# A change to a kernel

A Trainium2 kernel in raw Bass. Each change is traced through the code before it is run; then its result is given, and at the end why.

## The inputs

The reference program's inputs, by name, type and shape:

~~~text
x: float32 [2, 512, 128]
cond_1024: float32 [2, 128]
L0_cond_wi: float32 [128, 128]
L0_cond_ni: float32 [128]
L0_cond_wf: float32 [128, 128]
L0_cond_nf: float32 [128]
L0_cond_wg: float32 [128, 128]
L0_cond_ng: float32 [128]
L0_cond_wo: float32 [128, 128]
L0_cond_no_: float32 [128]
L0_cond_gn: float32 [128]
L0_cond_wm1: float32 [1024, 128]
L0_cond_nm1: float32 [128]
L0_cond_wm2: float32 [128, 512]
L0_cond_nm2: float32 [512]
L0_cond_wa0: float32 [128, 128]
L0_cond_na0: float32 [128]
L0_cond_wa1: float32 [1152, 128]
L0_cond_na1: float32 [128]
L0_cond_wa2: float32 [128, 576]
L0_cond_na2: float32 [576]
L0_cond_wa3: float32 [768, 128]
L0_cond_ba3: float32 [768]
L0_cond_na3: float32 [128]
L0_cond_wr: float32 [768]
L0_cond_wa4: float32 [768, 768]
L0_cond_ba4: float32 [768]
L0_cond_na4: float32 [768]
L1_cond_Wqkv: float32 [128, 384]
L1_cond_Wproj: float32 [128, 128]
L1_cond_bproj: float32 [128]
L1_cond_W1: float32 [128, 512]
L1_cond_b1: float32 [512]
L1_cond_W2: float32 [512, 128]
L1_cond_b2: float32 [128]
L1_cond_g1: float32 [128]
L1_cond_be1: float32 [128]
L1_cond_g2: float32 [128]
L1_cond_be2: float32 [128]
L1_cond_Wada: float32 [128, 768]
L1_cond_bada: float32 [768]
~~~

## The kernel

This version passes the check below. Parts that the changes do not touch are left out, as marked.

~~~python
from contextlib import ExitStack
import numpy as np
import concourse.bass as bass
import concourse.mybir as mybir
FP32 = mybir.dt.float32
BF16 = mybir.dt.bfloat16
ALU = mybir.AluOpType
ACT = mybir.ActivationFunctionType
AX = mybir.AxisListType
P = 128
B = 2
L = 512
D = 128
NT = L // P
H = 16
HD = D // H
MLP = 4 * D
ADA = 576
ADAC = -(-ADA // P)
OUT6 = 6 * D
OC = OUT6 // P
MAGIC = 12582912.0
CLIP = 1e-5
BF16_ONES = 1.0 + 2.0 ** -9 - 2.0 ** -16
BIG = -1e30
def _spans(*items):
    at, out = 0, {}
    for name, width in items:
        out[name] = (at, at + width)
        at += width
    return out, at
CW, CW_N = _spans(("wa0", D), ("wa1", 2 * ADA), ("wa2", ADAC * D), ("wa3", OUT6))
MW, MW_N = _spans(("wi", D), ("wf", D), ("wg", D), ("wo", D), ("wm1", 2 * MLP), ("wm2", MLP))
LW, LW_N = _spans(("Wada", OUT6), ("Wqkv", 3 * D), ("Wproj", D), ("W1", MLP), ("W2", MLP), ("Wqk0", 2 * D))
CR, CR_N = _spans(("c", D), ("na0", D), ("na1", D), ("na2", ADAC * P), ("na3", D), ("ba3", OUT6),
                  ("wr", OUT6), ("na4", OUT6), ("sel", 2 * P))
BR, BR_N = _spans(("ni", D), ("nf", D), ("ng", D), ("gn", D), ("no", D), ("nm1", D), ("nm2", MLP),
                  ("ba4", OUT6), ("bproj", D), ("b2", D))
CC, CC_N = _spans(("cT", B), ("g", 2), ("be", 2), ("b1", 4), ("bada", 4))
R1, R1_N = _spans(("bgate", 2 * D))
KC, KC_N = _spans(("ident", P), ("pickLo", P), ("pickHi", P), ("maskQlo", P), ("maskQhi", P // 2),
# ... lines 42 to 44 left out
MAIN = ["wi", "wf", "wg", "wo", "wm1", "wm2"]
WCOL = {n: i for i, n in enumerate(["wa0", "wa1", "wa2", "wa3", "wi", "wf", "wg", "wo", "wm1", "wm2", "wa4"])}
WCOUNT = {"wa0": D * D, "wa1": 2 * ADA * D, "wa2": D * ADA, "wa3": OUT6 * D, "wi": D * D, "wf": D * D,
          "wg": D * D, "wo": D * D, "wm1": 2 * MLP * D, "wm2": D * MLP, "wa4": OUT6 * OUT6}
Q_PART = [0, 0, 0, 1, 2, 1]
K_PART = [1, 2, 0, 0, 0, 1]
SROWS = HD * len(Q_PART)
XROWS = SROWS + 3
ROWS = P // 2
HG = 4
NG = H // HG
HH = H // 2
PICKED = 2
HP = 2 * PICKED
QK_SCALE = (HD ** -0.5, 1.0)
S_ITEMS = [(0, 0, 2), (0, 2, 2), (1, 0, 2), (1, 2, 2)] + [(qt, j, 1) for qt in (2, 3) for j in (0, 2, 1, 3)]
N_GROUPS = B * NG
def _rotation():
    order = []
    for n in range(N_GROUPS + 1):
        for i in range(len(S_ITEMS)):
            if n < N_GROUPS:
                order.append((n, i))
            if i == 2 and n >= 1:
                order.append((n - 1, "maxima"))
    return {what: k for k, what in enumerate(order)}
NUMBER = _rotation()
S_BANKS = (4, 5, 7)
ATT_BANKS = (7, 2)
PROJ_BANKS = (4, 3)
XHAT_BANKS = (5, 6)
W1_BANKS = ((7, 4, 5, 0), (2, 3, 0, 2))
W2_BANKS = (1, 4)
E_OLD = {1: 3, 4: 4}
E_NEW = {7: 0, 9: 1, 11: 2}
PV_AT = {5: 0, 6: 1, 7: 3, 10: 2}
PV_SLOTS = {0: 2, 1: 4, 3: 4, 2: 5}
SEMAPHORES = [
    "atT_pe", "atT_ready", "at_pe", "attn_ready", "biased", "c_gate", "c_mean", "c_mm", "c_q", "c_root", "c_row",
    "c_scale", "c_ssq", "c_tr", "c_xq", "consts_set", "dq4_pe", "dve_seq", "fT_pe", "fT_ready", "g_ready",
    "gate_pe", "gated", "gelu_ready", "h_ready", "half_ready", "hrow_pe", "inv_ready", "ld_bcast", "ld_col",
    "ld_const", "ld_l1", "ld_mainw", "ld_rows", "ld_x", "ln_root", "ln_var", "low_ready", "m_dq", "m_mean", "m_mm",
    "m_q", "m_q_act", "m_root", "m_ssq", "m_tr", "m_xq", "main_magic", "main_ready", "main_rounded", "masks_ready",
    "minv_ready", "mod_copied", "mod_pe", "mod_ready", "mx_ready", "niT_pe", "ni_ready", "nm_ready", "o_ready",
    "p_ready", "par_ready", "part0", "part1", "part2", "pr_pe", "prod_ready", "pv_pe", "pv_ready", "qk_pe",
    "rest_ready", "picks_init", "picks_ready", "picked_pe", "picked_act", "picked_dve", "s_pe", "s_used", "sg_ready", "sig_ready", "silu_c", "st_pe", "stack_init", "stored", "ug_ready",
    "uhT_pe", "uh_raw", "uh_ready", "uh_ready_act", "v_ones", "v_pe", "v_ready", "w1_pe", "w2_pe", "w4_magic",
    "w4_rounded", "wm1_pe", "wm2_pe", "wsum_ready", "wtot_pe", "x2_ready", "xh_ready", "xh_ready_dve", "xhatT_pe",
    "xhat_ready", "xmT_ready", "y_ready",
]
def build(nc, x, cond_w, wa4, cond_rows, main_w, l1_w, bcast_rows, cols, rows1, consts, out):
    with ExitStack() as ctx:
        def allocator(stack):
            return lambda name, shape, dt=FP32: stack.enter_context(nc.sbuf_tensor(name, shape, dt))
        ps = ctx.enter_context(nc.psum_tensor("ps", [P, 8 * 512], FP32))
        def bank(i, n=1):
            return ps[:, i * 512:(i + n) * 512]
        sb = allocator(ctx)
# ... lines 103 to 107 left out
        lw = sb("lw", [P, LW_N])
        ccol = sb("ccol", [P, CC_N])
        row1 = sb("row1", [1, R1_N])
        xs = sb("xs", [P, B * NT, D])
        xhat = sb("xhat", [P, B * NT, D])
        bnst = sb("bnst", [P, B * NT, 6])
        bnmv = sb("bnmv", [P, B * NT, 2])
        veps = sb("veps", [P, B * NT])
        rstd = sb("rstd", [P, B * NT])
        scT = sb("scT", [P, B])
        modc = sb("modc", [P, 4, B])
        gcol = sb("gcol", [P, 2, B])
        scol = sb("scol", [P, 2, B])
        wproj_g = sb("wproj_g", [P, B, D])
        bproj_g = sb("bproj_g", [P, B, D])
        w2_g = sb("w2_g", [P, B, MLP])
        b2_g = sb("b2_g", [P, B, D])
        xmT = [sb(f"xmT{b}", [P, L]) for b in range(B)]
        QS = [sb(f"QS{b}", [P, HH, L], BF16) for b in range(B)]
        KS = [sb(f"KS{b}", [P, HH, L], BF16) for b in range(B)]
# ... lines 128 to 174 left out
        mx = [lt(f"mx{b}", [P, NT, D]) for b in range(B)]
        u3 = [lt(f"u3{b}", [P, 3, NT, D]) for b in range(B)]
# ... lines 177 to 180 left out
        orow = [lt(f"orow{b}", [P, NT, D]) for b in range(B)]
# ... lines 182 to 187 left out
        PT = [sb("PT0", [P, 5, 1024])]
# ... lines 189 to 193 left out
        S = {n: ctx.enter_context(nc.semaphore(n)) for n in SEMAPHORES}
        ld_cw = [ctx.enter_context(nc.semaphore(f"ld_cw{i}")) for i in range(4)]
        q_stacked, k_stacked, nm_stacked = ([ctx.enter_context(nc.semaphore(f"{n}_stacked{i}")) for i in range(2)]
                                            for n in ("q", "k", "nm"))
        ld_w4 = [ctx.enter_context(nc.semaphore(f"ld_w4{i}")) for i in range(2)]
        ident = k_f[:, slice(*KC["ident"])]
        ident_b = k_b[:, slice(*KC["ident"])]
        def k_of(name, rows):
            return k_b[rows, slice(*KC[name])]
        def half_rows(j, n=ROWS):
            first = j // 2 * ROWS
            return slice(first, first + n)
        def slot_head(g, j):
            return g * 2 + j % 2
        def tok(t, n=D):
            return slice(t * n, (t + 1) * n)
        def tiles(b):
            return slice(b * NT, (b + 1) * NT)
        def over_tiles(v):
            return v.unsqueeze(1).to_broadcast([P, NT, v.shape[-1]])
        def brow_of(name):
            return brow[:, slice(*BR[name])]
        def crow_of(name, n=None):
            a, z = CR[name]
            return crow[:, a:z if n is None else a + n]
        def par_of(b, i):
            return over_tiles(par[:, b, i * D:(i + 1) * D])
        def cs_of(k, i, j=1):
            return cs[:, k, i:i + j]
        def mean_of(name, p=P):
            return wmean[0:p, WCOL[name]:WCOL[name] + 1]
        def weights(name, c=None):
            a, z = (CW if name in CW else MW)[name]
            n = {"wa2": D, "wm2": D}.get(name, z - a)
            return (cwq if name in CW else mwq)[:, a + (c or 0) * n:a + (c or 0) * n + n]
        COND = [(D, 1, "na0", "wa0", D, 0), (D, 1, "na1", "wa1", 2 * ADA, 1), (ADA, ADAC, "na2", "wa2", D, 0),
                (D, 1, "na3", "wa3", OUT6, 1), (OUT6, OC, "na4", "wa4", OUT6, 0)]
        RMS = 5
        block = ctx.enter_context(nc.Block())
        def stack_parts(queue, b, i, wanted=range(3)):
            stack, parts, done = ((QS[b], Q_PART, q_stacked[b]), (KS[b], K_PART, k_stacked[b]))[i]
            skip = HP if b == 0 else 0
            for want in wanted:
                queue.wait_ge((S["part0"], S["part1"], S["part2"])[want], 2 * b + i + 1)
                for slot in [s for s, p in enumerate(parts) if p == want]:
                    for half in range(2):
                        first = half * ROWS + slot * HD
                        queue.dma_start(stack[first:first + HD, skip:, :],
                                        part[b][i][want][half * ROWS + skip * HD:(half + 1) * ROWS, :]
                                        ).then_inc(done, 16)
        @block.sync
        def _(sp):
            sp.dma_start(crow[:, :], cond_rows).then_inc(S["ld_rows"], 16)
            for i, name in enumerate(("wa0", "wa1", "wa2", "wa3")):
                sp.dma_start(cw[:, slice(*CW[name])], cond_w[:, slice(*CW[name])]).then_inc(ld_cw[i], 16)
                if i == 0:
                    sp.dma_start(k_f[:, :], consts).then_inc(S["ld_const"], 16)
                    sp.dma_start(ccol[:, :], cols).then_inc(S["ld_col"], 16)
            sp.dma_start(xs[:, :, :], x.rearrange("p (t d) -> p t d", d=D)).then_inc(S["ld_x"], 16)
            half = OC // 2
            for i in range(2):
                sp.dma_start(w4[:, half * i:half * (i + 1), :],
                             wa4[:, half * i * OUT6:half * (i + 1) * OUT6].rearrange("p (c n) -> p c n", n=OUT6)
                             ).then_inc(ld_w4[i], 16)
            sp.dma_start(mw[:, :], main_w).then_inc(S["ld_mainw"], 16)
            sp.dma_start(brow[:, :], bcast_rows.to_broadcast([P, BR_N])).then_inc(S["ld_bcast"], 16)
            sp.dma_start(row1[:, :], rows1).then_inc(S["ld_l1"], 16)
            sp.dma_start(lw[:, :], l1_w).then_inc(S["ld_l1"], 16)
            sp.wait_ge(S["stack_init"], B)
            stack_parts(sp, 0, 0)
# ... lines 264 to 272 left out
            for b in range(B):
                sp.wait_ge(S["y_ready"], b + 1)
                sp.dma_start(out[:, b * NT * D:(b + 1) * NT * D].rearrange("p (t d) -> p t d", d=D),
                             xs[:, tiles(b), :]).then_inc(S["stored"], 16)
            sp.wait_ge(S["stored"], 16 * B)
        @block.gpsimd
        def _(pool):
            nc.gpsimd.memset(ones[:, :], 1.0).then_inc(S["consts_set"], 1)
            nc.gpsimd.memset(mhalf[:, :], -0.5).then_inc(S["consts_set"], 1)
            nc.gpsimd.memset(cu[:, :], 0.0).then_inc(S["consts_set"], 1)
            for b in range(B):
                nc.gpsimd.memset(KS[b][:, :, :].bitcast(FP32), BF16_ONES).then_inc(S["stack_init"], 1)
            pool.wait_ge(S["consts_set"], 3)
            def root(r, v):
                return nc.gpsimd.tensor_tensor(r, v, mhalf[0:v.shape[0], 0:v.shape[-1]], ALU.pow)
            def low(dst, src, name):
                c = WCOL[name]
                nc.gpsimd.tensor_scalar(dst, src, whalf[:, 1, c:c + 1], None, ALU.is_lt).then_inc(S["low_ready"], 1)
            def c_root(n, k):
                pool.wait_ge(S["c_mean"], n + 1)
                root(cs_of(k, 2), cs_of(k, 1)).then_inc(S["c_root"], 1)
            c_root(0, 0)
            nc.gpsimd.memset(picks[:, :, :, :, :].bitcast(FP32), 0.0).then_inc(S["picks_init"], 1)
            c_root(1, 1)
            pool.wait_ge(S["half_ready"], 2)
            for name in ("wa2", "wa3"):
                a, z = CW[name]
                low(cwq[:, a:z], cw[:, a:z], name)
            c_root(2, 2)
            c_root(3, 3)
            pool.wait_ge(S["half_ready"], 3)
            for c in W4_STEPS:
                low(w4q[:, c, :], w4[:, c, :], "wa4")
            c_root(4, RMS)
            c_root(5, 4)
            for b in range(B):
                pool.wait_ge(S["ln_var"], b + 1)
                root(rstd[:, tiles(b)], veps[:, tiles(b)]).then_inc(S["ln_root"], 1)
            for b in range(B):
                pool.wait_ge(S["mx_ready"], b + 1)
                nc.gpsimd.tensor_tensor(u3[b][:, 2, :, :], mx[b][:, :, :], over_tiles(brow_of("ng")), ALU.mult
                                        ).then_inc(S["ug_ready"], 1)
            for stage in range(3):
                for b in range(B if stage == 2 else 0):
                    pool.wait_ge(S["o_ready"], b + 1)
                    nc.gpsimd.tensor_tensor(u3[b][:, 0, :, :], orow[b][:, :, :], over_tiles(brow_of("no")), ALU.mult
                                            ).then_inc(S["ug_ready"], 1)
                for b in range(B):
                    pool.wait_ge(S["m_mean"], B * stage + b + 1)
                    root(rms[b][:, stage, :], vms[b][:, stage, :]).then_inc(S["m_root"], 1)
                if stage == 0:
                    pool.wait_ge(S["mod_copied"], 2)
                    for b in range(B):
                        ga, gm = gates[:, 0, b, :], gates[:, 1, b, :]
                        nc.gpsimd.tensor_tensor(wproj_g[:, b, :], lw[:, slice(*LW["Wproj"])], ga, ALU.mult
# ... lines 328 to 331 left out
                                                lw[:, slice(*LW["W2"])].rearrange("p (c n) -> p c n", n=D),
                                                gm.unsqueeze(1).to_broadcast([P, MLP // P, D]), ALU.mult
                                                ).then_inc(S["gated"], 1)
                        nc.gpsimd.tensor_tensor(b2_g[:, b, :], brow_of("b2"), gm, ALU.mult
                                                ).then_inc(S["gated"], 1)
            for b in range(B):
                pool.wait_ge(S["ln_var"], B + b + 1)
                root(rstd[:, tiles(b)], veps[:, tiles(b)]).then_inc(S["ln_root"], 1)
            for stage in range(3, 5):
                for b in range(B if stage == 3 else 0):
                    pool.wait_ge(S["mx_ready"], B + b + 1)
                    nc.gpsimd.tensor_tensor(u3[b][:, 0, :, :], mx[b][:, :, :], over_tiles(brow_of("nm1")), ALU.mult
                                            ).then_inc(S["ug_ready"], 1)
                if stage == 4:
                    for t in range(NT):
                        for b in range(B):
                            pool.wait_ge(S["prod_ready"], B * t + b + 1)
                            nc.gpsimd.tensor_tensor(uh[b][:, t, :], prod[b][t % 2][:, :], brow_of("nm2"), ALU.mult
                                                    ).then_inc(S["uh_raw"], 1)
                for b in range(B):
                    pool.wait_ge(S["m_mean"], B * stage + b + 1)
                    root(rms[b][:, stage, :], vms[b][:, stage, :]).then_inc(S["m_root"], 1)
            for b in range(B):
                pool.wait_ge(S["ln_var"], 2 * B + b + 1)
                root(rstd[:, tiles(b)], veps[:, tiles(b)]).then_inc(S["ln_root"], 1)
            pool.wait_ge(S["x2_ready"], B)
            pool.wait_ge(S["ln_root"], 3 * B)
            for b in range(B):
                nc.gpsimd.memset(V1[b][:, :, :, HD:HD + 1], 1.0).then_inc(S["v_ones"], 1)
                pool.wait_ge(S["stack_init"], B)
                stack_parts(pool, b, 1)
            pool.wait_ge(S["gated"], 4 * B)
            pool.wait_ge(S["xhat_ready"], B)
            for b in range(B):
                nc.gpsimd.tensor_tensor(xs[:, tiles(b), :], xs[:, tiles(b), :], over_tiles(bproj_g[:, b, :]), ALU.add
                                        ).then_inc(S["biased"], 1)
            for b in range(B):
                pool.wait_ge(S["ln_var"], 3 * B + b + 1)
                root(rstd[:, tiles(b)], veps[:, tiles(b)]).then_inc(S["ln_root"], 1)
                pool.wait_ge(S["xhat_ready"], B + b + 1)
                nc.gpsimd.tensor_tensor(xs[:, tiles(b), :], xs[:, tiles(b), :], over_tiles(b2_g[:, b, :]), ALU.add
                                        ).then_inc(S["biased"], 1)
        @block.scalar
        def _(act):
            def magnitudes(src, name, c=0):
                nc.scalar.activation(junk[:, 0:src.shape[-1]], src, ACT.Abs,
                                     accum_out=wsum[:, WCOL[name] + c:WCOL[name] + c + 1]
                                     ).then_inc(S["wsum_ready"], 1)
            def load_table(fn, i):
                nc.scalar.activation(unused[:, i:i + 1], ones[:, 0:1], fn)
            act.wait_ge(S["consts_set"], 3)
            act.wait_ge(S["ld_rows"], 16)
            nc.scalar.activation(cy[:, 0:D], crow_of("c"), ACT.Silu).then_inc(S["silu_c"], 1)
            act.wait_ge(S["ld_col"], 16)
# ... lines 386 to 421 left out
            def round4(c):
                nc.scalar.activation(w4[:, c, :], w4[:, c, :], ACT.Copy, bias=MAGIC, scale=winv[:, 10:11]
                                     ).then_inc(S["w4_magic"], 1)
                act.wait_ge(S["w4_magic"], W4_ROUND.index(c) + 1)
                nc.scalar.activation(w4q[:, c, :], w4[:, c, :], ACT.Copy, bias=-MAGIC).then_inc(S["w4_rounded"], 1)
# ... lines 427 to 454 left out
            for i, name in enumerate(MAIN):
                a, z = MW[name]
                act.wait_ge(S["main_magic"], i + 1)
                nc.scalar.activation(mwq[:, a:z], mw[:, a:z], ACT.Copy, bias=-MAGIC).then_inc(S["main_rounded"], 1)
            act.wait_ge(S["wsum_ready"], 16)
            act.wait_ge(S["gate_pe"], 1)
            nc.scalar.activation(gates[:, :, :, :].rearrange("p i b d -> p (i b d)"), bank(5), ACT.Copy
                                 ).then_inc(S["mod_copied"], 1)
            ssqs = [0]
            def squares(src, b, stage, width=D, ts=range(NT)):
                ring = 4 if width == D else 2
                for t in ts:
                    old = ssqs[0] - (ring - 1 if width == D or ssqs[0] > 4 * B * NT else 0)
                    if old > 0:
                        act.wait_ge(S["m_ssq"], old)
                    at = ssqs[0] % ring * width
                    nc.scalar.activation(junk[:, at:at + width], src(t), ACT.Square,
                                         accum_out=ssq[b][:, stage, t:t + 1]).then_inc(S["m_ssq"], 1)
                    ssqs[0] += 1
            def to_columns(dst, src, n):
                act.wait_ge(S["m_tr"], n + 1)
                nc.scalar.activation(dst, src, ACT.Copy, bias=-MAGIC).then_inc(S["m_xq"], 1)
            for b in range(B):
                act.wait_ge(S["mx_ready"], b + 1)
                squares(lambda t: mx[b][:, t, :], b, 0)
            def gate(b, j):
                act.wait_ge(S["m_mm"], 3 * b + j + 1)
                act.wait_ge(S["m_dq"], b + 1)
                for t in range(NT):
                    ins = nc.scalar.activation(fg[b][:, j, t, :], bank(4 * b + (3, 0, 1)[j])[:, tok(t)], ACT.Sigmoid,
                                               scale=dq[b][:, j, t:t + 1])
                ins.then_inc(S["sig_ready"], 1)
            load_table(ACT.Sigmoid, 0)
            for b in range(B):
                act.wait_ge(S["minv_ready"], b + 1)
                for t in range(NT):
                    nc.scalar.activation(u3[b][:, 2, t, :], u3[b][:, 2, t, :], ACT.Copy, bias=MAGIC,
                                         scale=minv[b][:, 2, t:t + 1]).then_inc(S["m_q_act"], 1)
                for j in range(3):
                    to_columns(xq3[b][:, j, :], bank(4 * b + j), 3 * b + j)
# ... lines 495 to 514 left out
            for b in range(B):
                act.wait_ge(S["o_ready"], b + 1)
                squares(lambda t: orow[b][:, t, :], b, 2)
            def quantise(b, stage, dst):
                act.wait_ge(S["minv_ready"], B * (stage - 1) + b + 1)
                for t in range(NT // 2, NT):
                    nc.scalar.activation(dst[:, t, :], dst[:, t, :], ACT.Copy, bias=MAGIC,
                                         scale=minv[b][:, 0, t:t + 1]
                                         ).then_inc(S["uh_ready_act" if stage == 4 else "m_q_act"], 1)
            for b in range(B):
                quantise(b, 2, u3[b][:, 0, :, :])
            for b in range(B):
                to_columns(xq3[b][:, 0, :], bank(4 * b + 1), 6 + b)
            for b in range(B):
                act.wait_ge(S["mx_ready"], B + b + 1)
                squares(lambda t: mx[b][:, t, :], b, 3)
            for b in range(B):
                quantise(b, 3, u3[b][:, 0, :, :])
            for b in range(B):
                to_columns(xq3[b][:, 1, :], bank(4 * b + 3), 8 + b)
            for t in range(NT + 1):
                for b in range(B):
                    if t < NT:
                        act.wait_ge(S["wm1_pe"], B * t + b + 1)
                        act.wait_ge(S["m_dq"], B * 2 + b + 1)
                        if t >= 2:
                            act.wait_ge(S["prod_ready"], B * (t - 2) + b + 1)
                        nc.scalar.activation(sg[b][t % 2][:, :], bank(4 * b + 2 * (t % 2)), ACT.Silu,
                                             scale=dq[b][:, 0, t:t + 1]).then_inc(S["sg_ready"], 1)
                    if t >= 1:
                        act.wait_ge(S["prod_ready"], B * (t - 1) + b + 1)
# ... lines 546 to 553 left out
            def modulate_columns(b, i):
                act.wait_ge(S["xhatT_pe"], B * i + b + 1)
                src = bank((1, XHAT_BANKS[b])[i])
                nc.scalar.activation(xmT[b][:, :], src, ACT.Identity, bias=scol[:, i, b:b + 1],
                                     scale=gcol[:, i, b:b + 1]).then_inc(S["xmT_ready"], 1)
            def columns_of_attention(b):
                act.wait_ge(S["atT_pe"], b + 1)
                nc.scalar.activation(xmT[b][:, :], bank(ATT_BANKS[b]), ACT.Copy).then_inc(S["atT_ready"], 1)
# ... lines 562 to 565 left out
            def picked(g, low, i, n, bk):
                act.wait_ge(S["picked_pe"], n)
                if i == 0:
                    ins = nc.scalar.activation(QS[0][:, slot_head(g, low), :], bank(bk), ACT.Copy)
                else:
                    ins = nc.scalar.activation(KS[0][:, slot_head(g, low), :], bank(bk), ACT.Identity,
                                               bias=k_f[:, KC["kone"][0]:KC["kone"][1]])
                ins.then_inc(S["picked_act"], 1)
            for b in range(B):
                for i in range(2):
                    act.wait_ge(S["qk_pe"], 2 * b + i + 1)
                    nc.scalar.activation(part[b][i][0][:, :], bank(2 + i), ACT.Copy,
                                         scale=QK_SCALE[i]).then_inc(S["part0"], 1)
                for i in range(2):
                    act.wait_ge(S["rest_ready"], 2 * b + i + 1)
                    nc.scalar.activation(part[b][i][1][:, :], rest[b][i][:, :], ACT.Copy).then_inc(S["part1"], 1)
                if b == 0:
                    modulate_columns(1, 0)
                    picked(0, 0, 0, 1, 4)
                    picked(0, 1, 0, 3, 6)
                act.wait_ge(S["v_pe"], b + 1)
                nc.scalar.activation(V1[b][:, :, :, 0:HD].rearrange("p t h d -> p (t h) d"),
                                     bank(0).rearrange("p (n d) -> p n d", d=HD), ACT.Copy
# ... lines 589 to 592 left out
            def exp_slot(n, s):
                if s == 0 and n >= 2:
                    act.wait_ge(S["pv_pe"], n - 1)
                use = 5 * n + s
                act.wait_ge(S["st_pe"], use + 1)
                nc.scalar.activation(PT[n % 2][:, s, :], bank(2 * (use % 2), 2), ACT.Exp
                                     ).then_inc(S["p_ready"], 1)
# ... lines 600 to 614 left out
            def gelu(b):
                for c in range(MLP // P):
                    act.wait_ge(S["w1_pe"], 4 * b + c + 1)
                    nc.scalar.activation(hid[b][:, c * L:(c + 1) * L], bank(W1_BANKS[b][c]), ACT.Gelu,
                                         bias=ccol[:, CC["b1"][0] + c:CC["b1"][0] + c + 1]
                                         ).then_inc(S["gelu_ready"], 1)
# ... lines 621 to 624 left out
        def _(dve):
            seq = [0]
            def then(ins):
                seq[0] += 1
                ins.then_inc(S["dve_seq"], 1)
                dve.wait_ge(S["dve_seq"], seq[0])
            def later(ins):
                seq[0] += 1
                ins.then_inc(S["dve_seq"], 1)
            def settle():
                dve.wait_ge(S["dve_seq"], seq[0])
            V = nc.vector
# ... lines 637 to 649 left out
            def high(dst, src, name, lows):
                c = WCOL[name]
                if lows:
                    dve.wait_ge(S["low_ready"], lows)
                then(V.scalar_tensor_tensor(dst, src, whalf[:, 0, c:c + 1], dst, ALU.is_gt, ALU.subtract))
            def ternary(dst, src, name):
                c = WCOL[name]
                then(V.tensor_scalar(dst, src, whalf[:, 1, c:c + 1], None, ALU.is_lt))
                high(dst, src, name, 0)
            def clip4(c):
                dve.wait_ge(S["w4_rounded"], W4_ROUND.index(c) + 1)
                then(V.tensor_scalar(w4q[:, c, :], w4q[:, c, :], -1.0, 1.0, ALU.max, ALU.min))
            def high4(c):
                high(w4q[:, c, :], w4[:, c, :], "wa4", 2 + W4_STEPS.index(c) + 1)
            def ln_stats(ts, eps):
                for t in ts:
                    V.bn_stats(bnst[:, t, :], xs[:, t, :]).then_inc(S["dve_seq"], 1)
                    seq[0] += 1
                dve.wait_ge(S["dve_seq"], seq[0])
                for t in ts:
                    V.bn_aggr(bnmv[:, t, :], bnst[:, t, :]).then_inc(S["dve_seq"], 1)
                    seq[0] += 1
                dve.wait_ge(S["dve_seq"], seq[0])
                V.tensor_scalar(veps[:, ts[0]:ts[-1] + 1], bnmv[:, ts[0]:ts[-1] + 1, 1], eps, None, ALU.add
                                ).then_inc(S["ln_var"], 1)
            def ln_apply(ts, n, done=None):
                dve.wait_ge(S["ln_root"], n)
                for t in ts:
                    ins = V.tensor_scalar(xhat[:, t, :], xs[:, t, :], bnmv[:, t, 0:1], rstd[:, t:t + 1],
                                          ALU.subtract, ALU.mult)
                    if done is not None and t == ts[-1]:
                        ins.then_inc(done, 1)
                    elif t == ts[-1]:
                        then(ins)
            def c_mean(k, n, i, eps):
                dve.wait_ge(S["c_ssq"], i)
                V.tensor_scalar(cs_of(k, 1), cs_of(k, 0), 1.0 / n, eps, ALU.mult, ALU.add).then_inc(S["c_mean"], 1)
            def c_quantise(k, i):
                n, chunks, _, w, _, _ = COND[k]
                then(V.tensor_reduce(cs_of(k, 3), cu[:, 0:n], AX.X, ALU.max, apply_absolute_value=True))
                dve.wait_ge(S["c_root"], i)
                then(V.scalar_tensor_tensor(cs_of(k, 4), cs_of(k, 1), CLIP / 127, cs_of(k, 2), ALU.mult, ALU.mult))
                then(V.scalar_tensor_tensor(cs_of(k, 5), cs_of(k, 3), 1.0 / 127, cs_of(k, 4), ALU.mult, ALU.max))
                then(V.reciprocal(cs_of(k, 6), cs_of(k, 5)))
                V.tensor_scalar(cq[:, 0:chunks * P], cu[:, 0:chunks * P], cs_of(k, 6), MAGIC, ALU.mult, ALU.add
                                ).then_inc(S["c_q"], 1)
            def row_done(ins, i):
                ins.then_inc(S["c_row"], 1)
                dve.wait_ge(S["c_row"], i)
            def c_scale(k):
                n, chunks, _, w, _, _ = COND[k]
                V.scalar_tensor_tensor(cs_of(k, 7), cs_of(k, 5), mean_of(w, B), cs_of(k, 2), ALU.mult, ALU.mult
                                       ).then_inc(S["c_scale"], 1)
            def c_columns(k):
                chunks = COND[k][1]
                dve.wait_ge(S["c_tr"], k + 1)
                V.tensor_scalar(cxq[:, 0:chunks, :].rearrange("p c b -> p (c b)"), bank(6)[:, 0:chunks * B],
                                MAGIC, None, ALU.subtract).then_inc(S["c_xq"], 1)
# ... lines 708 to 711 left out
            c_quantise(0, 1)
            dve.wait_ge(S["ld_const"], 16)
            V.tensor_copy(k_b[:, :], k_f[:, :]).then_inc(S["masks_ready"], 1)
            means(0, 2, 1, 1)
# ... lines 716 to 727 left out
            means(2, 2, 2, 2)
            dve.wait_ge(S["ld_x"], 16)
            ln_stats(list(range(NT)), 1e-6)
            a, z = CW["wa2"]
# ... lines 732 to 781 left out
            def parameters(b):
                dve.wait_ge(S["c_mm"], 5 + b)
                V.scalar_tensor_tensor(par[:, b, :], bank(2 * b, 2)[:, 0:OUT6], dq4[:, b:b + 1], brow_of("ba4"),
                                       ALU.mult, ALU.add).then_inc(S["par_ready"], 1)
                dve.wait_ge(S["par_ready"], b + 1)
            def modulate(b, i):
                then(V.scalar_tensor_tensor(mx[b][:, :, :], par_of(b, i + 1), 1.0, xhat[:, tiles(b), :],
                                            ALU.add, ALU.mult))
                V.tensor_tensor(mx[b][:, :, :], mx[b][:, :, :], par_of(b, i), ALU.add).then_inc(S["mx_ready"], 1)
            def m_mean(b, stage, width=D, eps=1e-8):
                dve.wait_ge(S["m_ssq"], (B * stage + b + 1) * NT if width == D else B * NT * (stage + 1) - (B - 1 - b))
                V.tensor_scalar(vms[b][:, stage, :], ssq[b][:, stage, :], 1.0 / width, eps, ALU.mult, ALU.add
                                ).then_inc(S["m_mean"], 1)
            def m_steps(b, stage):
                n = 3 if stage == 0 else 1
                dve.wait_ge(S["m_root"], B * stage + b + 1)
                then(V.scalar_tensor_tensor(guard[b][:, :], vms[b][:, stage, :], CLIP / 127, rms[b][:, stage, :],
                                            ALU.mult, ALU.mult))
                then(V.scalar_tensor_tensor(stepq[b][:, 0:n, :], amax[b][:, 0:n, :], 1.0 / 127,
                                            guard[b][:, :].unsqueeze(1).to_broadcast([P, n, NT]),
                                            ALU.mult, ALU.max))
                ins = V.reciprocal(minv[b][:, 0:n, :], stepq[b][:, 0:n, :])
                n = B * (0, 0, 1, 2, 3)[stage] + b + 1
                ins.then_inc(S["minv_ready"], 1)
                dve.wait_ge(S["minv_ready"], n)
            def m_scales(b, stage, names):
                for j, name in enumerate(names):
                    ins = V.scalar_tensor_tensor(dq[b][:, j, :], stepq[b][:, j, :], mean_of(name), rms[b][:, stage, :],
                                                 ALU.mult, ALU.mult)
                ins.then_inc(S["m_dq"], 1)
                return ins
            def m_quantise(b, j, ts=range(NT)):
                for t in ts:
                    ins = V.tensor_scalar(u3[b][:, j, t, :], u3[b][:, j, t, :], minv[b][:, j, t:t + 1], MAGIC,
                                          ALU.mult, ALU.add)
                ins.then_inc(S["m_q"], 1)
# ... lines 818 to 822 left out
            def main_clip(first, end):
                cols = slice(MW[MAIN[first]][0], MW[MAIN[end - 1]][1])
                dve.wait_ge(S["main_rounded"], end)
                V.tensor_scalar(mwq[:, cols], mwq[:, cols], -1.0, 1.0, ALU.max, ALU.min).then_inc(S["main_ready"], 1)
            main_clip(0, 4)
            for b in range(B):
                dve.wait_ge(S["mx_ready"], b + 1)
                then(V.tensor_tensor(u3[b][:, 0:2, :, :], mx[b][:, :, :].unsqueeze(1).to_broadcast([P, 2, NT, D]),
                                     brow[:, 0:2 * D].rearrange("p (j d) -> p j d", d=D).unsqueeze(2)
                                     .to_broadcast([P, 2, NT, D]), ALU.mult))
                m_mean(b, 0)
                dve.wait_ge(S["ug_ready"], b + 1)
                then(V.tensor_reduce(amax[b][:, :, :], u3[b][:, :, :, :], AX.X, ALU.max, apply_absolute_value=True))
                m_steps(b, 0)
# ... lines 837 to 849 left out
            def silu(b, j):
                for t in range(NT):
                    ins = V.scalar_tensor_tensor(fg[b][:, j, t, :], bank(4 * b + (3, 0, 1)[j])[:, tok(t)],
                                                 dq[b][:, j, t:t + 1], fg[b][:, j, t, :], ALU.mult, ALU.mult)
                then(ins)
            for b in range(B):
                dve.wait_ge(S["m_dq"], b + 1)
                dve.wait_ge(S["sig_ready"], 3 * b + 2)
                silu(b, 0)
# ... lines 859 to 869 left out
            for b in range(B):
                m_mean(b, 1, eps=1e-5)
            for b in range(B):
                dve.wait_ge(S["m_root"], B + b + 1)
                dve.wait_ge(S["g_ready"], b + 1)
                for t in range(NT):
                    ins = V.scalar_tensor_tensor(orow[b][:, t, :], bank(4 * b)[:, tok(t)], rms[b][:, 1, t:t + 1],
                                                 fg[b][:, 2, t, :], ALU.mult, ALU.mult)
                ins.then_inc(S["o_ready"], 1)
            for b in range(B):
                m_mean(b, 2)
                dve.wait_ge(S["ug_ready"], B + b + 1)
                later(V.tensor_reduce(amax[b][:, 0, :], u3[b][:, 0, :, :], AX.X, ALU.max, apply_absolute_value=True))
            settle()
            for b in range(B):
                m_steps(b, 2)
                m_quantise(b, 0, range(NT // 2))
                m_scales(b, 2, ["wo"])
            def residual(b, src, i, done=None):
                then_n = [V.scalar_tensor_tensor(mx[b][:, t, :], src[:, tok(t)], dq[b][:, 0, t:t + 1],
                                                 par[:, b, i * D:(i + 1) * D], ALU.mult, ALU.mult)
                          for t in range(NT)]
                then(then_n[-1])
                ins = V.tensor_tensor(xs[:, tiles(b), :], xs[:, tiles(b), :], mx[b][:, :, :], ALU.add)
                if done is not None:
                    seq_wait(ins, done, b + 1)
                else:
                    then(ins)
            def seq_wait(ins, done, value):
                ins.then_inc(done, 1)
                dve.wait_ge(done, value)
            for b in range(B):
                dve.wait_ge(S["m_mm"], 6 + b + 1)
                dve.wait_ge(S["m_dq"], B * 1 + b + 1)
                residual(b, bank(4 * b + 2), 2)
                ln_stats(list(range(b * NT, b * NT + NT)), 1e-6)
            for b in range(B):
                ln_apply(list(range(b * NT, b * NT + NT)), B + b + 1)
                modulate(b, 3)
            for b in range(B):
                m_mean(b, 3)
                dve.wait_ge(S["ug_ready"], 2 * B + b + 1)
                later(V.tensor_reduce(amax[b][:, 0, :], u3[b][:, 0, :, :], AX.X, ALU.max, apply_absolute_value=True))
            settle()
            for b in range(B):
                m_steps(b, 3)
                m_quantise(b, 0, range(NT // 2))
                m_scales(b, 3, ["wm1"])
            for t in range(NT + 1):
                for b in range(B):
                    if t < NT:
                        dve.wait_ge(S["sg_ready"], B * t + b + 1)
                        dve.wait_ge(S["m_dq"], B * 2 + b + 1)
                        if t >= 2:
                            dve.wait_ge(S["m_ssq"], 4 * B * NT + B * (t - 2) + b + 1)
# ... lines 925 to 941 left out
            def gated_copies(b):
                dve.wait_ge(S["uhT_pe"], b + 1)
                for c in range(MLP // P // 2, MLP // P):
                    V.tensor_scalar(xh[b][:, c, :], bank(4 * b + c), -MAGIC, None, ALU.add
                                    ).then_inc(S["xh_ready_dve"], 1)
            gated_copies(0)
            for b in range(B):
                dve.wait_ge(S["wm2_pe"], b + 1)
                dve.wait_ge(S["m_dq"], B * 3 + b + 1)
                residual(b, bank(4 * b), 5, S["x2_ready"])
                ln_stats(list(range(b * NT, b * NT + NT)), 1e-5)
                if b == 0:
                    gated_copies(1)
                    ln_apply(list(range(NT)), 2 * B + 1, S["xhat_ready"])
            ln_apply(list(range(NT, B * NT)), 2 * B + 2, S["xhat_ready"])
            def split_rest(b):
                for i in range(2):
                    dve.wait_ge(S["part0"], 2 * b + i + 1)
                    V.scalar_tensor_tensor(rest[b][i][:, :], bank(2 + i), QK_SCALE[i], part[b][i][0][:, :],
                                           ALU.mult, ALU.subtract).then_inc(S["rest_ready"], 1)
            def split_last(b):
                for i in range(2):
                    dve.wait_ge(S["part1"], 2 * b + i + 1)
                    V.tensor_tensor(part[b][i][2][:, :], rest[b][i][:, :], part[b][i][1][:, :], ALU.subtract
                                    ).then_inc(S["part2"], 1)
# ... lines 967 to 973 left out
            def row_maxima(n, i):
                qt, h0, nh = S_ITEMS[i]
                k = NUMBER[n, i]
                w = (qt + 1) * P
                dve.wait_ge(S["s_pe"], k + 1)
                V.tensor_reduce(negmax[n % 2][:, qt, h0:h0 + nh],
                                bank(S_BANKS[k % 3])[:, 0:nh * w].rearrange("p (h w) -> p h w", w=w),
                                AX.X, ALU.max, negate=True).then_inc(S["s_used"], 1)
            def split_maxima(n):
                nm = negmax[n % 2][:, :, :].rearrange("p t (a h) -> p t a h", a=2)
                left = nmrest[:, :, :].rearrange("p t (a h) -> p t a h", a=2)
                pt = nmpart[n % 2]
                dve.wait_ge(S["s_used"], NUMBER[n, len(S_ITEMS) - 1] + 1)
                then(V.tensor_copy(pt[:, :, :, 0, :], nm))
                then(V.tensor_tensor(left, nm, pt[:, :, :, 0, :], ALU.subtract))
                then(V.tensor_copy(pt[:, :, :, 1, :], left))
                V.tensor_tensor(pt[:, :, :, 2, :], left, pt[:, :, :, 1, :], ALU.subtract
                                ).then_inc(S["nm_ready"], 1)
            def copy_maxima(n):
                k = NUMBER[n, "maxima"]
                dve.wait_ge(S["s_pe"], k + 1)
                if n >= 2:
                    dve.wait_ge(nm_stacked[n % 2], 32 * (n // 2))
                V.tensor_copy(nmT[n % 2][:, :], bank(S_BANKS[k % 3])[0:3 * HG, 0:L // 2].bitcast(BF16)
                              ).then_inc(S["s_used"], 1)
            def divide(n):
                b, g = divmod(n, NG)
                dve.wait_ge(S["at_pe"], n + 1)
                src = bank(6).rearrange("p (n w) -> p n w", w=32)
                then(V.reciprocal(rden[n % 2][:, :, :], src[:, :, HD:HD + 1]))
                V.tensor_tensor(attn[b][:, :, g * HG * HD:(g + 1) * HG * HD].rearrange("p t (h d) -> p t h d", d=HD),
                                src[:, :, 0:HD].rearrange("p (t h) d -> p t h d", h=HG),
                                rden[n % 2][:, :, :].rearrange("p (t h) d -> p t h d", h=HG)
                                .to_broadcast([P, NT, HG, HD]), ALU.mult).then_inc(S["attn_ready"], 1)
            def add_attention(b):
                dve.wait_ge(S["pr_pe"], b + 1)
                dve.wait_ge(S["biased"], b + 1)
                then(V.tensor_tensor(xs[:, tiles(b), :], xs[:, tiles(b), :],
                                     bank(PROJ_BANKS[b]).rearrange("p (t d) -> p t d", d=D), ALU.add))
                ln_stats(list(range(b * NT, b * NT + NT)), 1e-5)
# ... lines 1014 to 1041 left out
        def _(pe):
            T = nc.tensor
            def totals(first, n, sums):
                pe.wait_ge(S["wsum_ready"], sums)
                bk = 4 if first == 4 else 7
                T.matmul(bank(bk)[:, first:first + n], ones[:, :], wsum[:, first:first + n], start=True, stop=True
                         ).then_inc(S["wtot_pe"], 1)
            def c_transpose(k):
                pe.wait_ge(S["c_q"], k + 1)
                for c in range(COND[k][1]):
                    ins = T.transpose(bank(6)[:, c * B:(c + 1) * B], cq[:, tok(c)], ident[0:B, 0:B])
                ins.then_inc(S["c_tr"], 1)
            def c_product(k):
                n, chunks, _, w, n_out, bk = COND[k]
                pe.wait_ge(S["c_xq"], k + 1)
                for a in range(0, n_out, 512):
                    z = min(a + 512, n_out)
                    for c in range(chunks):
                        ins = T.matmul(bank(bk + a // 512)[0:B, 0:z - a], cxq[:, c, :], weights(w, c)[:, a:z],
                                       start=(c == 0), stop=(c == chunks - 1))
                ins.then_inc(S["c_mm"], 1)
# ... lines 1063 to 1111 left out
            def to_columns(dst, src, done):
                for t in range(NT):
                    ins = T.transpose(dst[:, tok(t)], src(t), ident)
                ins.then_inc(done, 1)
            def rows_product(b, dst, j, name, done):
                for t in range(NT):
                    ins = T.matmul(dst[:, tok(t)], xq3[b][:, j, tok(t)], weights(name), start=True, stop=True)
                ins.then_inc(done, 1)
# ... lines 1120 to 1161 left out
            def gated_columns(b, ts):
                half = NT // 2
                for t in ts:
                    if t < half:
                        pe.wait_ge(S["uh_ready"], half * b + t + 1)
                    else:
                        pe.wait_ge(S["uh_ready_act"], half * b + t - half + 1)
                    for c in range(MLP // P):
                        ins = T.transpose(bank(4 * b + c)[:, tok(t)], uh[b][:, t, tok(c)], ident)
                if ts[-1] == NT - 1:
                    ins.then_inc(S["uhT_pe"], 1)
            def second_product(b):
                pe.wait_ge(S["xh_ready"], 2 * (b + 1))
                pe.wait_ge(S["xh_ready_dve"], 2 * (b + 1))
                for t in range(NT):
                    for c in range(MLP // P):
                        ins = T.matmul(bank(4 * b)[:, tok(t)], xh[b][:, c, tok(t)], weights("wm2", c),
                                       start=(c == 0), stop=(c == MLP // P - 1))
                ins.then_inc(S["wm2_pe"], 1)
# ... lines 1181 to 1185 left out
            def pick(g, low, i, p, bk):
                pe.wait_ge((S["part0"], S["part1"], S["part2"])[p], i + 1)
                return T.matmul(bank(bk), picks[:, i, p, slot_head(g, low), :], part[0][i][p][:, :],
                                start=(p == 0), stop=(p == 2))
# ... lines 1190 to 1240 left out
            def maxima(n):
                k = NUMBER[n, "maxima"]
                pe.wait_ge(S["s_used"], k - 2)
                pe.wait_ge(S["nm_ready"], n + 1)
                dst = bank(S_BANKS[k % 3])[0:3 * HG, 0:L // 2].bitcast(BF16)
                for t in range(NT):
                    ins = T.transpose(dst[:, tok(t)], nmpart[n % 2][:, t, :, :, :].rearrange("p a c h -> p (a c h)"), ident_b)
                ins.then_inc(S["s_pe"], 1)
            def p_at(j, kt):
                half, low = divmod(j, 2)
                if kt == 2:
                    return 4, half * L + low * 2 * P
                return low if kt == 0 else 2 + low, half * L + (3 * P if kt == 3 else 0)
# ... lines 1254 to 1291 left out
            def values_rows(n):
                pe.wait_ge(S["pv_ready"], n + 1)
                to_columns(bank(6), lambda t: pvs[n % 2][:, tok(t)], S["at_pe"])
            def columns_of_attention(b):
                pe.wait_ge(S["attn_ready"], NG * (b + 1))
                to_columns(bank(ATT_BANKS[b]), lambda t: attn[b][:, t, :], S["atT_pe"])
            def projection(b):
                pe.wait_ge(S["gated"], 4 * B)
                pe.wait_ge(S["atT_ready"], b + 1)
                for t in range(NT):
                    ins = T.matmul(bank(PROJ_BANKS[b])[:, tok(t)], xmT[b][:, tok(t)], wproj_g[:, b, :],
                                   start=True, stop=True)
                ins.then_inc(S["pr_pe"], 1)
            def norm_columns(b):
                pe.wait_ge(S["xhat_ready"], B + b + 1)
                to_columns(bank(XHAT_BANKS[b]), lambda t: xhat[:, b * NT + t, :], S["xhatT_pe"])
            def up(b, cs):
                pe.wait_ge(S["xmT_ready"], B + b + 1)
                a = LW["W1"][0]
                for c in cs:
                    T.matmul(bank(W1_BANKS[b][c]), lw[:, a + c * P:a + (c + 1) * P], xmT[b][:, :],
                             start=True, stop=True).then_inc(S["w1_pe"], 1)
            def down(b, t, c, dst):
                pe.wait_ge(S["gelu_ready"], 4 * b + c + 1)
                return T.matmul(dst, hid[b][:, c * L + t * P:c * L + (t + 1) * P], w2_g[:, b, c * D:(c + 1) * D],
                                start=(c == 0), stop=(c == MLP // P - 1))
# ... lines 1318 to 1361 left out
def kernel(**inputs):
# ... lines 1363 to 1368 left out
    def chunks(w):
        return w.reshape(-1, P, w.shape[1]).transpose(1, 0, 2).reshape(P, -1)
    def pad(v, n):
        return _np.concatenate([v, _np.zeros((n - v.shape[0],) + v.shape[1:], v.dtype)])
    def rows2(v):
        return _np.broadcast_to(v, (B, v.shape[-1]))
# ... lines 1375 to 1408 left out
    for name, v in packed.items():
        v = _np.ascontiguousarray(v)
        arrays[f"in_{name}"] = v
        args.append(nc.dram_tensor(f"in_{name}", v.shape, _mybir.dt.from_np(v.dtype), kind="ExternalInput").ap())
    args.append(nc.dram_tensor("out_rows", (P, B * NT * D), FP32, kind="ExternalOutput").ap())
# ... lines 1414 to 1418 left out
~~~

## The check

Each version is built for the chip and then run in the instruction-level simulator with its race detector on. The run must end, and the outputs must be finite and agree with the reference within bounds. A version can fail by a data race, a semaphore race, a deadlock, NaN or inf, wrong values, a read of memory that it has not written, or a refusal by the build. The simulator fills memory that was never written with NaN and refuses most reads of bytes that still belong to an earlier tile.

## Change 1, to the kernel above

~~~diff
--- before.py
+++ after.py
@@ -83,7 +83,7 @@
     "atT_pe", "atT_ready", "at_pe", "attn_ready", "biased", "c_gate", "c_mean", "c_mm", "c_q", "c_root", "c_row",
     "c_scale", "c_ssq", "c_tr", "c_xq", "consts_set", "dq4_pe", "dve_seq", "fT_pe", "fT_ready", "g_ready",
     "gate_pe", "gated", "gelu_ready", "h_ready", "half_ready", "hrow_pe", "inv_ready", "ld_bcast", "ld_col",
-    "ld_const", "ld_l1", "ld_mainw", "ld_rows", "ld_x", "ln_root", "ln_var", "low_ready", "m_dq", "m_mean", "m_mm",
+    "ld_const", "ld_l1", "ld_mainw", "ld_rows", "ld_x", "ln_bias", "ln_root", "xhat_mid", "ln_var", "low_ready", "m_dq", "m_mean", "m_mm",
     "m_q", "m_q_act", "m_root", "m_ssq", "m_tr", "m_xq", "main_magic", "main_ready", "main_rounded", "masks_ready",
     "minv_ready", "mod_copied", "mod_pe", "mod_ready", "mx_ready", "niT_pe", "ni_ready", "nm_ready", "o_ready",
     "p_ready", "par_ready", "part0", "part1", "part2", "pr_pe", "prod_ready", "pv_pe", "pv_ready", "qk_pe",
@@ -114,6 +114,7 @@
         bnmv = sb("bnmv", [P, B * NT, 2])
         veps = sb("veps", [P, B * NT])
         rstd = sb("rstd", [P, B * NT])
+        nbias = sb("nbias", [P, B * NT])
         scT = sb("scT", [P, B])
         modc = sb("modc", [P, 4, B])
         gcol = sb("gcol", [P, 2, B])
@@ -313,9 +314,9 @@
                 nc.gpsimd.tensor_tensor(u3[b][:, 2, :, :], mx[b][:, :, :], over_tiles(brow_of("ng")), ALU.mult
                                         ).then_inc(S["ug_ready"], 1)
             for stage in range(3):
-                for b in range(B if stage == 2 else 0):
-                    pool.wait_ge(S["o_ready"], b + 1)
-                    nc.gpsimd.tensor_tensor(u3[b][:, 0, :, :], orow[b][:, :, :], over_tiles(brow_of("no")), ALU.mult
+                if stage == 2:
+                    pool.wait_ge(S["o_ready"], 1)
+                    nc.gpsimd.tensor_tensor(u3[0][:, 0, :, :], orow[0][:, :, :], over_tiles(brow_of("no")), ALU.mult
                                             ).then_inc(S["ug_ready"], 1)
                 for b in range(B):
                     pool.wait_ge(S["m_mean"], B * stage + b + 1)
@@ -338,9 +339,9 @@
                 pool.wait_ge(S["ln_var"], B + b + 1)
                 root(rstd[:, tiles(b)], veps[:, tiles(b)]).then_inc(S["ln_root"], 1)
             for stage in range(3, 5):
-                for b in range(B if stage == 3 else 0):
-                    pool.wait_ge(S["mx_ready"], B + b + 1)
-                    nc.gpsimd.tensor_tensor(u3[b][:, 0, :, :], mx[b][:, :, :], over_tiles(brow_of("nm1")), ALU.mult
+                if stage == 3:
+                    pool.wait_ge(S["mx_ready"], B + 1)
+                    nc.gpsimd.tensor_tensor(u3[0][:, 0, :, :], mx[0][:, :, :], over_tiles(brow_of("nm1")), ALU.mult
                                             ).then_inc(S["ug_ready"], 1)
                 if stage == 4:
                     for t in range(NT):
@@ -523,8 +524,16 @@
                                          ).then_inc(S["uh_ready_act" if stage == 4 else "m_q_act"], 1)
             for b in range(B):
                 quantise(b, 2, u3[b][:, 0, :, :])
+            def centre(b, n, done):
+                act.wait_ge(S["ln_bias"], n)
+                for t in range(b * NT, b * NT + NT):
+                    ins = nc.scalar.activation(xhat[:, t, :], xs[:, t, :], ACT.Identity, bias=nbias[:, t:t + 1],
+                                               scale=rstd[:, t:t + 1])
+                ins.then_inc(done, 1)
             for b in range(B):
                 to_columns(xq3[b][:, 0, :], bank(4 * b + 1), 6 + b)
+            for b in range(B):
+                centre(b, b + 1, S["xhat_mid"])
             for b in range(B):
                 act.wait_ge(S["mx_ready"], B + b + 1)
                 squares(lambda t: mx[b][:, t, :], b, 3)
@@ -576,6 +585,8 @@
                     act.wait_ge(S["qk_pe"], 2 * b + i + 1)
                     nc.scalar.activation(part[b][i][0][:, :], bank(2 + i), ACT.Copy,
                                          scale=QK_SCALE[i]).then_inc(S["part0"], 1)
+                if b == 0:
+                    centre(1, B + 1, S["xhat_ready"])
                 for i in range(2):
                     act.wait_ge(S["rest_ready"], 2 * b + i + 1)
                     nc.scalar.activation(part[b][i][1][:, :], rest[b][i][:, :], ACT.Copy).then_inc(S["part1"], 1)
@@ -681,6 +692,10 @@
                         ins.then_inc(done, 1)
                     elif t == ts[-1]:
                         then(ins)
+            def ln_bias(b, n):
+                dve.wait_ge(S["ln_root"], n)
+                V.scalar_tensor_tensor(nbias[:, tiles(b)], bnmv[:, tiles(b), 0], -1.0, rstd[:, tiles(b)],
+                                       ALU.mult, ALU.mult).then_inc(S["ln_bias"], 1)
             def c_mean(k, n, i, eps):
                 dve.wait_ge(S["c_ssq"], i)
                 V.tensor_scalar(cs_of(k, 1), cs_of(k, 0), 1.0 / n, eps, ALU.mult, ALU.add).then_inc(S["c_mean"], 1)
@@ -876,9 +891,11 @@
                     ins = V.scalar_tensor_tensor(orow[b][:, t, :], bank(4 * b)[:, tok(t)], rms[b][:, 1, t:t + 1],
                                                  fg[b][:, 2, t, :], ALU.mult, ALU.mult)
                 ins.then_inc(S["o_ready"], 1)
+            then(V.tensor_tensor(u3[1][:, 0, :, :], orow[1][:, :, :], over_tiles(brow_of("no")), ALU.mult))
             for b in range(B):
                 m_mean(b, 2)
-                dve.wait_ge(S["ug_ready"], B + b + 1)
+                if b == 0:
+                    dve.wait_ge(S["ug_ready"], B + 1)
                 later(V.tensor_reduce(amax[b][:, 0, :], u3[b][:, 0, :, :], AX.X, ALU.max, apply_absolute_value=True))
             settle()
             for b in range(B):
@@ -902,13 +919,20 @@
                 dve.wait_ge(S["m_mm"], 6 + b + 1)
                 dve.wait_ge(S["m_dq"], B * 1 + b + 1)
                 residual(b, bank(4 * b + 2), 2)
+                if b:
+                    ln_bias(0, B + 1)
                 ln_stats(list(range(b * NT, b * NT + NT)), 1e-6)
             for b in range(B):
-                ln_apply(list(range(b * NT, b * NT + NT)), B + b + 1)
+                dve.wait_ge(S["xhat_mid"], b + 1)
                 modulate(b, 3)
+                if b == 0:
+                    ln_bias(1, B + 2)
+            dve.wait_ge(S["mx_ready"], 2 * B)
+            then(V.tensor_tensor(u3[1][:, 0, :, :], mx[1][:, :, :], over_tiles(brow_of("nm1")), ALU.mult))
             for b in range(B):
                 m_mean(b, 3)
-                dve.wait_ge(S["ug_ready"], 2 * B + b + 1)
+                if b == 0:
+                    dve.wait_ge(S["ug_ready"], B + 2)
                 later(V.tensor_reduce(amax[b][:, 0, :], u3[b][:, 0, :, :], AX.X, ALU.max, apply_absolute_value=True))
             settle()
             for b in range(B):
@@ -953,7 +977,7 @@
                 if b == 0:
                     gated_copies(1)
                     ln_apply(list(range(NT)), 2 * B + 1, S["xhat_ready"])
-            ln_apply(list(range(NT, B * NT)), 2 * B + 2, S["xhat_ready"])
+            ln_bias(1, 2 * B + 2)
             def split_rest(b):
                 for i in range(2):
                     dve.wait_ge(S["part0"], 2 * b + i + 1)
~~~

### Trace

1. Hunks in order.
- Semaphores `ln_bias` and `xhat_mid` are added, and an SBUF tensor `nbias` [P, 8] fp32, 32 bytes per partition.
- Pool stage 2 computes `u3[0][:, 0]` from `orow[0]` only; the b=1 trip and its `o_ready` wait go.
- Pool stage 3 does the same with `mx[0]`, waiting for `mx_ready` 3.
- ACT gains `centre`, writing `xhat` from `xs`, `nbias` and `rstd`: twice for the middle norm (`xhat_mid`), once for batch 1 of the third norm (`xhat_ready`).
- DVE gains `ln_bias`, writing `nbias`.
- DVE computes `u3[1][:, 0]` from `orow[1]`; its `ug_ready` wait remains for b=0 at 3.
- DVE drops the middle `ln_apply`, waits on `xhat_mid`, calls `ln_bias` twice, and computes `u3[1][:, 0]` from `mx[1]` after a wait on `mx_ready` 4; `ug_ready` is awaited at 4.
- The third norm's `ln_apply` of batch 1 becomes `ln_bias(1, 6)`.

2. Do the `ug_ready` counts still match? Pool increments it twice in the "ng" loop (1, 2), once in stage 2 (3), once in stage 3 (4). The DVE waits are `b + 1` = 1, 2, then `B + 1` = 3, then `B + 2` = 4. They agree, and no printed wait expects 5 or 6.

3. Do the `ln_root` and `ln_bias` counts match? Pool's roots reach 2 after the first norm, 4 after the middle, 6 after the third. DVE's waits in `ln_bias` are 3, 4 and 6. DVE increments `ln_bias` to 1, 2, 3; ACT waits for 1, 2 (`centre(b, b + 1)`) and 3 (`B + 1`). These match.

4. Can the middle norm deadlock? ACT finishes both `to_columns(..., 6 + b)` before `centre(0)`. DVE's `residual(1)` needs `m_mm` 8, which rests on those earlier ACT operations. DVE then runs `ln_bias(0, 3)`, whose root Pool emits after `ln_var` 3, already incremented by `ln_stats` of batch 0. ACT centres batch 0 and raises `xhat_mid` to 1. DVE modulates batch 0 and runs `ln_bias(1, 4)`; ACT centres batch 1, and DVE proceeds at 2. Pool's stage 3 needs `mx_ready` 3, given by `modulate(0, 3)`. No cycle appears.

5. Are the operands of `centre` written and visible? `xs` of a batch is finished by `residual`, whose last add passes through `then`. `bnmv` is completed by the second wait in `ln_stats`. `rstd` reaches DVE by `ln_root`, and ACT by `ln_bias`. `nbias[:, tiles(b)]` is written by the instruction carrying the `ln_bias` increment. The bias and scale are [P, 1] columns in SBUF, a form ACTIVATE takes. The earlier reader of `xhat`, the first operation of `modulate(b, 0)`, went through `then`, so the overwrite is ordered. `ln_stats` of batch 1 beside `ln_bias(0)` touches other tiles of `bnmv`.

6. Is `nbias` reused safely? `ln_bias(1, 6)` overwrites tiles 4 to 7, last read by ACT's middle `centre(1)`. DVE waited for `xhat_mid` 2 since then, so that read is complete.

7. Can two engines incrementing `xhat_ready` confuse a wait? DVE raises it to 1 in `ln_apply(0)`, then issues `ln_bias(1, 6)`. ACT's increment follows `ln_bias` 3, issued after DVE's increment on a strict FIFO engine. Later DVE increments come only after `pr_pe`, behind the attention work. Whether PE asks for `xhat_ready` 2 before its q/k product of batch 0, while ACT wants `qk_pe` 2 before `centre(1)`, lies in PE lines left out; this is undecided.

8. Is the new DVE product after the middle modulation ordered? `modulate(1, 3)` ends with an unawaited write of `mx[1]` that raises `mx_ready` to 4. The added line `dve.wait_ge(S["mx_ready"], 2 * B)` asks for 4. Only then does `u3[1][:, 0]` get `mx[1] * nm1`. The write-to-read pair on one engine is closed, and the product passes through `then`.

9. Is the sibling product in stage 2 ordered too? For b=1 the preceding loop issues four instructions, t = 0 to 3:
`ins = V.scalar_tensor_tensor(orow[b][:, t, :], bank(4 * b)[:, tok(t)], ...)`
followed by `ins.then_inc(S["o_ready"], 1)`, which raises `o_ready` to 2. The next line is
`then(V.tensor_tensor(u3[1][:, 0, :, :], orow[1][:, :, :], over_tiles(brow_of("no")), ALU.mult))`.
`then` attaches an increment to the new instruction and waits after it; it does not wait before. The last wait DVE performed is `g_ready` 2, ahead of all four batch 1 writes. Nothing on DVE waits for `o_ready` 2, nor do these writes raise `dve_seq`.

10. Does queue order rescue that read? The reader covers `orow[1]` for t = 0 to 3, 512 fp32 values per partition. The t = 3 write of 128 values is immediately in front of it. The Trainium skill's VectorE page states that the DRAIN does not make a same-engine read-after-write safe: without a semaphore, a following operation read the tail of the previous result stale. In the old code Pool's `pool.wait_ge(S["o_ready"], b + 1)` covered exactly this pair, and the b=1 trip of that wait left with the block. The other DVE chains here (`modulate`, `silu`, `residual`, `divide`) put a wait between writer and reader. The suspicion stands as an unordered access.

11. Is the target `u3[1][:, 0]` itself free at that point? Its earlier PE transposes precede `m_tr`, ACT's copies and the matmul behind `m_mm`. `sig_ready`, awaited by `silu` for b=1, covers that chain. The destination is closed; only the source is open.

12. Weighing: counts, table operands, `nbias` reuse and the `mx[1]` product close. The `orow[1]` read has no wait on any schedule, since both instructions are adjacent on DVE, so it should be reported every run. It is reached before the middle norm and well before the undecided PE ordering of step 7. Forecast: the race detector flags DVE's write of `orow[1]` against DVE's read for `u3[1][:, 0]`.

Verdict before the run: it fails with a data race (chance of passing: 4 in 100).

### Result

The version failed with a data race.

~~~text
RaceCondition: Single-core race (core 0)
READ(orow1) without proper synchronization with prior op WRITE(orow1) which is DVE instruction #193, but this READ is only synchronized with DVE instructions through #188.
Prior Instruction I-1151 : DVE TensorScalarPtr wait:S[g_ready]>=2 out=[dt.float32@orow1_set:[[512, 128], [1, 128]]] in=[dt.float32@ps_set+2048:[[4096, 128], [1, 128]], dt.float32@rms1_set+4:[[20, 128], [1, 1]], dt.float32@fg1_set+1024:[[1536, 128], [1, 128]]] op0=AluOpType.mult reverse0=False op1=AluOpType.mult reverse1=False apply_transpose=False is_tensor_scalar_addr=False is_scalar_tensor_tensor=True is_tensor_tensor_scan=False negate_second_output=False 
Current Instruction I-1155 : DVE TensorTensor out=[dt.float32@u31_set:[[1536, 128], [1, 512]]] in=[dt.float32@orow1_set:[[512, 128], [1, 512]], dt.float32@brow_set+512:[[2304, 128], [0, 4], [1, 128]]] op=AluOpType.mult  update:S[dve_seq]++1
~~~

## Trying a fix

Step 9 found this fault. I-1151, DVE #193, is its t = 0 write of `orow[1]`; I-1155 is the added `then(V.tensor_tensor(u3[1][:, 0, :, :], ...` read, synchronized only through #188. A wait for `o_ready` 2 before that read covers all four writes; the `mx[1]` sibling already waits.

~~~diff
--- before.py
+++ after.py
@@ -892,4 +892,5 @@
                                                  fg[b][:, 2, t, :], ALU.mult, ALU.mult)
                 ins.then_inc(S["o_ready"], 1)
+            dve.wait_ge(S["o_ready"], B)
             then(V.tensor_tensor(u3[1][:, 0, :, :], orow[1][:, :, :], over_tiles(brow_of("no")), ALU.mult))
             for b in range(B):
~~~

The t = 3 write of batch 1 raises `o_ready` to 2, and the earlier writes complete before it on the same engine, so the product reads finished rows. Both increments are issued before the wait, so it adds no cycle and changes no count. The remaining risk is what the race hid: whether the left-out PE lines ask for `xhat_ready` 2 before batch 0's `qk_pe`, which would deadlock the third norm. The existing per-batch order makes that unlikely. Chance of passing: 83 in 100.

The patched version passed the check.

The pass confirms that the added `o_ready` wait orders the read, and that no race, deadlock or wrong value lay behind it in the simulator; the patched version was not run on a chip. It cures the fault. It adds only the order that the read needs, and the moved product stays on DVE. The "existing per-batch order" named in the try was a guess at left-out PE lines. No second place to mend appears in the printed lines.

## Why change 1 failed

The Trainium skill's VectorE page gives the rule: queue order on the Vector engine does not make a read after a write safe.

Before the change, Pool read `orow[1]` behind `pool.wait_ge(S["o_ready"], b + 1)`, so the read waited for the last write's increment.

No wait orders the pair on a chip either. The skill measured stale data where a bf16 `tensor_copy` read the tail of a tile that the operation before it had just written, and one intervening DVE operation removed it. Here only the t=3 write is adjacent, and the read reaches its columns after 384 others in each partition, so whether it would meet stale data is not shown; this kernel was not run on a chip.

The trace in hindsight. The forecast was right; steps 9 and 10 decided it.

Step 10's "covered exactly this pair" is loose: the wait ordered the same writes before the same product, but that product then read on Pool.

Step 5 says that the last add of `residual` passes through `then`. That holds for the middle norm; before the third norm the add goes through `seq_wait` on `x2_ready`, which also waits, so the order stands.

Step 10 stressed the t=3 write, while the message names t=0; both lie in the unordered set.

Step 7's doubt about `xhat_ready` and `qk_pe` rested on left-out PE lines. The patched version differs from the failing one by one wait only, so its pass settles that doubt for the simulator. It likewise bears out the counts of steps 2 and 3, the order of steps 4 and 6 and the `mx[1]` product of step 8. Step 11 leaned partly on left-out lines.

To carry over. When a read comes to stand on DVE behind DVE's own write of the same data, by a move from Pool or otherwise, check that a DVE wait that covers the writes, such as one for the last write's increment, or an explicit drain stands between them; a helper such as `then` that waits only after its own instruction does not order that instruction behind the writes before it.
